# A change to a kernel

A Trainium2 kernel in raw Bass. Each change is traced through the code before it is run; then its result is given, and at the end why.

## The reference

~~~python
import numpy as np
import jax
import jax.numpy as jnp
def _softmax(x, axis=-1):
    return jax.nn.softmax(x, axis=axis)
def _gelu(x):
    return jax.nn.gelu(x, approximate=True)
def _silu(x):
    return jax.nn.silu(x)
def _sigmoid(x):
    return jax.nn.sigmoid(x)
def _layernorm(x, axis=-1, eps=1e-05):
    m = jnp.mean(x, axis=axis, keepdims=True)
    v = jnp.var(x, axis=axis, keepdims=True)
    return (x - m) / jnp.sqrt(v + eps)
def _scatter_add(tgt, idx, src, axis=0):
    return tgt.at[idx].add(src)
def _segment_sum(src, seg, n):
    return jax.ops.segment_sum(src, seg, n)
kernel_name = 'mk_adj_ffn_d1_adj_r2_43191f'
def setup_inputs(seed: int=0):
    np.random.seed(seed)
    _w = jnp.asarray
    def _rec_inputs():
        import jax
        import jax.numpy as jnp
        _gk = jax.random.key(seed)
        x = 7.22e-05 + 1 * jax.random.normal(jax.random.fold_in(_gk, 1), (2048, 256), jnp.float32)
        _a = jax.random.bernoulli(jax.random.fold_in(_gk, 2), 0.000976562, (2048, 2048))
        _a = jnp.logical_or(_a, jnp.eye(2048, dtype=bool))
        _af = _a.astype(jnp.float32)
        _af = _af * jax.random.uniform(jax.random.fold_in(_gk, 3), (2048, 2048), jnp.float32, 0.05, 1)
        adj = _af
        return (x, adj)
    x, adj = _rec_inputs()
    def _L0_gnn_setup():
        import jax, jax.numpy as jnp
        import numpy as np
        N = 8192
        F_IN = 256
        F_OUT = 256
        key = jax.random.key(seed)
        k = jax.random.split(key, 6)
        h = jax.random.normal(k[0], (N, F_IN), dtype=jnp.float32)
        adj = jax.random.uniform(k[1], (N, N), dtype=jnp.float32)
        W_neigh = jax.random.normal(k[2], (F_OUT, F_IN), dtype=jnp.float32) * (1.0 / np.sqrt(F_IN))
        b_neigh = jax.random.normal(k[3], (F_OUT,), dtype=jnp.float32) * 0.01
        W_self = jax.random.normal(k[4], (F_OUT, F_IN), dtype=jnp.float32) * (1.0 / np.sqrt(F_IN))
        b_self = jax.random.normal(k[5], (F_OUT,), dtype=jnp.float32) * 0.01
        return {'h': h, 'adj': adj, 'W_neigh': W_neigh, 'b_neigh': b_neigh, 'W_self': W_self, 'b_self': b_self}
    _L0_gnn_all = _L0_gnn_setup()
    _L0_gnn_in = {k: v for k, v in _L0_gnn_all.items() if k in ('W_neigh', 'b_neigh', 'W_self', 'b_self')}
    del _L0_gnn_all
    def _L0_ffn_setup():
        import jax, jax.numpy as jnp
        import numpy as np
        D_MODEL = 256
        N_EXPERTS = 8
        D_FF = 1024
        TOP_K = 2
        B, S = (2, 1024)
        key = jax.random.key(seed)
        ks = jax.random.split(key, 4)
        init = lambda k, shape, fan_in: jax.random.normal(k, shape, jnp.float32) / np.float32(np.sqrt(fan_in))
        return {'x': jax.random.normal(ks[0], (B, S, D_MODEL), jnp.float32), 'Wg': init(ks[1], (D_MODEL, N_EXPERTS), D_MODEL), 'bg': jnp.zeros((N_EXPERTS,), jnp.float32), 'W1': init(ks[2], (N_EXPERTS, D_MODEL, D_FF), D_MODEL), 'b1': jnp.zeros((N_EXPERTS, D_FF), jnp.float32), 'W2': init(ks[3], (N_EXPERTS, D_FF, D_MODEL), D_FF), 'b2': jnp.zeros((N_EXPERTS, D_MODEL), jnp.float32)}
    _L0_ffn_all = _L0_ffn_setup()
    _L0_ffn_in = {k: v for k, v in _L0_ffn_all.items() if k in ('Wg', 'bg', 'W1', 'b1', 'W2', 'b2')}
    del _L0_ffn_all
    return {'x': x, 'adj': adj, 'L0_gnn_W_neigh': _L0_gnn_in['W_neigh'], 'L0_gnn_b_neigh': _L0_gnn_in['b_neigh'], 'L0_gnn_W_self': _L0_gnn_in['W_self'], 'L0_gnn_b_self': _L0_gnn_in['b_self'], 'L0_ffn_Wg': _L0_ffn_in['Wg'], 'L0_ffn_bg': _L0_ffn_in['bg'], 'L0_ffn_W1': _L0_ffn_in['W1'], 'L0_ffn_b1': _L0_ffn_in['b1'], 'L0_ffn_W2': _L0_ffn_in['W2'], 'L0_ffn_b2': _L0_ffn_in['b2']}
def reference(x, adj, L0_gnn_W_neigh, L0_gnn_b_neigh, L0_gnn_W_self, L0_gnn_b_self, L0_ffn_Wg, L0_ffn_bg, L0_ffn_W1, L0_ffn_b1, L0_ffn_W2, L0_ffn_b2):
    import jax
    import jax.numpy as jnp
    def _L0_gnn_ref(h, adj, W_neigh, b_neigh, W_self, b_self):
        import jax, jax.numpy as jnp
        import numpy as np
        N = 8192
        F_IN = 256
        F_OUT = 256
        deg = jnp.sum(adj, axis=1, keepdims=True) + 1e-05
        adj_norm = adj / deg
        h_neigh = adj_norm @ h
        out = h_neigh @ W_neigh.T + b_neigh + h @ W_self.T + b_self
        return jax.nn.relu(out)
    def _L0_ffn_ref(x, Wg, bg, W1, b1, W2, b2):
        import jax, jax.numpy as jnp
        import numpy as np
        D_MODEL = 256
        N_EXPERTS = 8
        D_FF = 1024
        TOP_K = 2
        B, S = (2, 1024)
        b, s, d = x.shape
        xt = x.reshape(-1, d)
        logits = xt @ Wg + bg
        probs = jax.nn.softmax(logits, axis=-1)
        top_p, top_i = jax.lax.top_k(probs, TOP_K)
        top_p = top_p / top_p.sum(axis=-1, keepdims=True)
        T = xt.shape[0]
        combine = jnp.zeros((T, N_EXPERTS), x.dtype).at[jnp.arange(T)[:, None], top_i].add(top_p)
        h = jax.nn.relu(jnp.einsum('td,edf->etf', xt, W1) + b1[:, None, :])
        y = jnp.einsum('etf,efd->etd', h, W2) + b2[:, None, :]
        out = jnp.einsum('te,etd->td', combine, y)
        return out.reshape(b, s, d)
    x = x + _L0_gnn_ref(_layernorm(x, axis=-1), adj, L0_gnn_W_neigh, L0_gnn_b_neigh, L0_gnn_W_self, L0_gnn_b_self)
    x = x + _L0_ffn_ref(_layernorm(x, axis=-1)[None], L0_ffn_Wg, L0_ffn_bg, L0_ffn_W1, L0_ffn_b1, L0_ffn_W2, L0_ffn_b2)[0]
    return x
_drawn_inputs = setup_inputs
def setup_inputs(seed=0):
    import zlib
    import numpy as np
    out = dict(_drawn_inputs(seed))
    spreads = {'L0_ffn_bg': (0.0, 0.1), 'L0_ffn_b1': (0.0, 0.1), 'L0_ffn_b2': (0.0, 0.1)}
    factors = {'L0_gnn_b_neigh': 3.613, 'L0_gnn_b_self': 3.109}
    for name, (base, spread) in spreads.items():
        noise = np.random.default_rng([zlib.crc32(name.encode()), seed]).standard_normal(out[name].shape)
        drawn = base * np.exp(spread * noise) if base else spread * noise
        out[name] = jnp.asarray(drawn.astype(out[name].dtype))
    for name, factor in factors.items():
        out[name] = (out[name] * factor).astype(out[name].dtype)
    return out
~~~

## The kernel

This version passes the check below. Parts that the changes do not touch are left out, as marked.

~~~python
from contextlib import ExitStack
import concourse.bass as bass
from concourse import mybir
F32 = mybir.dt.float32
F32R = mybir.dt.float32r
BF16 = mybir.dt.bfloat16
I32 = mybir.dt.int32
U32 = mybir.dt.uint32
ALU = mybir.AluOpType
ACT = mybir.ActivationFunctionType
AX = mybir.AxisListType
Rows = bass.IndirectOffsetOnAxis
P = 128
# ... lines 14 to 20 stand in the diff
    T = N // P
    DC = D // P
    FC = F // P
    G1 = D + 2
    HALF = N // 2
    WW = DC * F + FC * D
    WCH = WW // 4
# ... lines 28 to 37 stand in the diff
        def sem(name):
            return ctx.enter_context(nc.semaphore(name))
        def sems(name, n=2):
            return [sem(f"{name}{j}") for j in range(n)]
        ident = sb("ident", [P, P])
        upper = sb("upper", [P, P], BF16)
# ... lines 44 to 49 stand in the diff
        bias_s = sb("bias_s", [P, D])
        bias = sb("bias", [P, D])
# ... lines 52 to 54 left out
        mv = sb("mv", [P, T, 2])
        ln = sb("ln", [P, 4, T])
        hn = sb("hn", [P, 2, D])
        adj_raw = sb("adj_raw", [P, 2, N])
        split = sb("split", [P, max(4 * WW, T * (G1 + D) + 4 * N)], F32R)
# ... lines 60 to 71 stand in the diff
        others = sb("others", [P, P], BF16)
        first_rows = sb("first_rows", [P, E], BF16)
# ... lines 74 to 104 stand in the diff
        y_c = sb("y_c", [P, 2, 2, D])
        g_hi = split[:, 0:T * G1].rearrange("p (t c) -> p t c", c=G1)
        g_lo = split[:, T * G1:T * G1 + T * D].rearrange("p (t c) -> p t c", c=D)
        def adj_split(b, part):
            at = T * (G1 + D) + (2 * b + part) * N
# ... lines 110 to 112 left out
        gw_raw = y_c[:].rearrange("p b j d -> p (b j d)").rearrange("p (c f) -> p c f", c=DC)
        gw_hi = h_hi[:, 0:FC // 2, :].rearrange("p a t -> p (a t)").rearrange("p (c f) -> p c f", c=DC)
        gw_lo = h_hi[:, FC // 2:FC, :].rearrange("p a t -> p (a t)").rearrange("p (c f) -> p c f", c=DC)
        bank = [ctx.enter_context(nc.psum_tensor(f"bank{j}", [P, 512], F32)) for j in range(8)]
# ... lines 117 to 125 stand in the diff
        hn_ready, ht_ps, ht_hi, ht_lo = sem("hn_ready"), sem("ht_ps"), sem("ht_hi"), sem("ht_lo")
        gs_ps, g_hi_ready, g_done = sem("gs_ps"), sem("g_hi_ready"), sem("g_done")
        adj_in = sems("adj_in")
# ... lines 129 to 152 stand in the diff
        CHOICE = 4
        LN2 = 8
        def settle(eng, name):
            eng.sem_inc(passed[name], 1)
        def last_of(eng):
            eng.wait_ge(table_ready, 1)
            return eng.value_load(last_turn[0:1, 0:1], min_val=0, max_val=TURNS - 1)
        with nc.Block() as block:
            @block.sync
            def _(sp):
                x_v = x.rearrange("(t p) d -> p t d", p=P)
                for j in range(4):
                    sp.dma_start(x_sb[:, 4 * j:4 * j + 4, :], x_v[:, 4 * j:4 * j + 4, :]).then_inc(x_in[j], 16)
                sp.dma_start(gw_raw[:, :, 0:D], wn_t.rearrange("(c p) f -> p c f", p=P)).then_inc(gw_in, 16)
                sp.dma_start(gw_raw[:, :, D:2 * D], ws_t.rearrange("(c p) f -> p c f", p=P)).then_inc(gw_in, 16)
                sp.dma_start(bias_n[:], b_neigh[None, :].to_broadcast([P, D])).then_inc(bias_in, 16)
                sp.dma_start(bias_s[:], b_self[None, :].to_broadcast([P, D])).then_inc(bias_in, 16)
                sp.dma_start(wg_sb[:], wg.rearrange("(c p) e -> p c e", p=P)).then_inc(bias_in, 16)
# ... lines 171 to 178 stand in the diff
                for b in range(2):
                    sp.wait_ge(adj_lo, 2 * b + 2)
                    sp.dma_start(adj_raw[:, b, :], adj_t[2 + b]).then_inc(adj_in[b], 16)
# ... lines 182 to 188 stand in the diff
                        sp.wait_ge(adj_lo, 4 * k + 2 * b + 6)
# ... lines 190 to 200 stand in the diff
                    sp.dma_start(w_raw[:, b, :], w12[bass.ds(e, 1)].rearrange("a p n -> (a p) n")).then_inc(w_in[b], 16)
                def hold(s, value):
                    sp.wait_ge(s, value)
# ... lines 204 to 233 stand in the diff
                with sp.Fori(1, TURNS) as k:
                    with sp.If(k < last + 1):
                        for b in range(2):
                            ahead(2 * k + b, b)
                for j in range(2):
# ... lines 239 to 255 stand in the diff
                pool.iota(thr[:], [[SLOT, 8]], base=0, channel_multiplier=0, allow_small_or_imprecise_dtypes=True)
# ... lines 257 to 327 stand in the diff
                act.activation(warm[:, 0:1], ones[:, 0:1], ACT.Sqrt)
                act.wait_ge(gw_in, 32)
# ... lines 330 to 332 left out
                def rows_high(i, b):
                    act.wait_ge(ht_ps, i + 1)
                    act.activation(zt[:, 2 * D * b:2 * D * b + D], bank[b][:, 0:D], ACT.Copy).then_inc(ht_hi, 1)
# ... lines 336 to 379 left out
                def high_w(b, c, k):
                    act.wait_ge(w_in[b], 16 * k + 16)
                    cols = slice(c * WCH, c * WCH + WCH)
                    act.activation(w_split(b, 0)[:, cols], w_raw[:, b, cols], ACT.Copy).then_inc(w_hi_ready, 1)
                def high_z(s):
# ... lines 385 to 394 stand in the diff
                    if not isinstance(s, int) or s >= 1:
# ... lines 396 to 429 left out
                last = last_of(act)
# ... lines 431 to 436 left out
            def _(dve):
# ... lines 438 to 442 left out
                for j in range(4):
                    dve.wait_ge(x_in[j], 16)
                    for t in range(4 * j, 4 * j + 4):
                        last = dve.bn_stats(stats[:, t, :], x_sb[:, t, :])
# ... lines 447 to 450 left out
                for t in range(T - 4, T):
                    last = dve.bn_aggr(mv[:, t, :], stats[:, t, :])
# ... lines 453 to 502 left out
                dve.wait_ge(consts, 2)
                def pick(i, b, step):
                    if step > 0:
                        dve.wait_ge(route, CHOICE * i + step)
                    if step == 0:
                        dve.wait_ge(logit_ps, i + 1)
# ... lines 509 to 546 stand in the diff
                        pick(i - 2, b, 0)
                    after(2)
# ... lines 549 to 560 stand in the diff
                        pick(i - 2, b, 2)
                    if lows:
                        low(i + 2, b, 0, k + 1)
                    after(3)
                    dve.bn_stats(stats[:, 0, :], x1[:, b, :]).then_inc(dve_own, 1)
# ... lines 566 to 574 left out
                    dve.reciprocal(sm[:, 5:6], sm[:, 4:5]).then_inc(dve_own, 1)
                    after(5)
                    dve.scalar_tensor_tensor(out=sm[:, 6:7], in0=sm[:, 5:6], scalar=-0.5, in1=sm[:, 5:6],
                                             op0=ALU.mult, op1=ALU.mult).then_inc(dve_own, 1)
                    after(6)
                    dve.scalar_tensor_tensor(out=sm[:, 7:8], in0=mv[:, 0, 1:2], scalar=EPS, in1=sm[:, 6:7],
                                             op0=ALU.add, op1=ALU.mult).then_inc(dve_own, 1)
                    after(7)
# ... lines 583 to 628 stand in the diff
                    dve.tensor_tensor(w_split(b, 1)[:, cols], w_raw[:, b, cols], w_split(b, 0)[:, cols],
                                      ALU.subtract).then_inc(w_lo_ready, 1)
                def low_z(s):
                    dve.wait_ge(zt_hi_ready, s + 1)
                    dve.tensor_tensor(zt[:, 2 * D:4 * D], bank[6][:], zt[:, 0:2 * D], ALU.subtract).then_inc(zt_lo_ready, 1)
                def slot(s, b):
# ... lines 635 to 645 stand in the diff
                        dve.wait_ge(hid_relu, RELUS[-1] * s + RELUS[q])
# ... lines 647 to 651 left out
                        dve.tensor_tensor(h_lo[:, 2 * q:2 * q + 2, :].rearrange("p a t -> p (a t)"), raw, hi,
                                          ALU.subtract).then_inc(hid_lo, 1)
# ... lines 654 to 669 left out
                last = last_of(dve)
# ... lines 671 to 675 left out
            def _(pe):
                pe.wait_ge(consts, 2)
                def rows_t(i, b):
# ... lines 679 to 681 left out
                    for c in range(DC):
                        last = pe.transpose(bank[b][:, c * P:c * P + P], hn[:, b, c * P:c * P + P], ident[:])
                    last.then_inc(ht_ps, 1)
                def products(out_ap, terms):
                    for n, (o, w, m) in enumerate(terms):
                        last = pe.matmul(o, w, m, start=(n == 0), stop=(n == len(terms) - 1), skip_group_check=True)
# ... lines 688 to 711 left out
                def aggregate(b, j0, j1):
                    hi, lo = adj_split(b, 0), adj_split(b, 1)
                    for j in range(j0, j1):
                        jj = slice(j * P, j * P + P)
                        pe.matmul(bank[b][:, 0:G1], hi[:, jj], g_hi[:, j, :], start=(j == 0), stop=False, skip_group_check=True)
                        pe.matmul(bank[b][:, 0:D], hi[:, jj], g_lo[:, j, :], start=False, stop=False, skip_group_check=True)
# ... lines 718 to 729 stand in the diff
                    if not isinstance(i, int) or i >= 1:
                        pe.wait_ge(route, CHOICE * i - CHOICE + 1)
                    for c in range(DC):
                        last = pe.matmul(bank[7][:, 0:E], ztf[:, c * P:c * P + P], wg_sb[:, c, :], start=(c == 0), stop=(c == DC - 1))
                    last.then_inc(logit_ps, 1)
                def ranks(i, b):
                    if isinstance(i, int) and i == 0:
                        pe.matmul(bank[5][:, 0:E], ones[:], first_rows[:], start=True, stop=True, skip_group_check=True)
                    else:
                        pe.wait_ge(hot_used, i)
                        pe.matmul(bank[5][:, 0:E], others[:], mask[:, 1 - b, :], start=False, stop=True, skip_group_check=True)
# ... lines 741 to 753 stand in the diff
                        logits(i - 2)
                    aggregate(b, T // 2, T - 2)
                    if back >= 3:
# ... lines 757 to 771 stand in the diff
                pe.wait_ge(hot_used, T)
# ... lines 773 to 780 stand in the diff
                        for c in range(DC):
                            last = pe.transpose(bank[6][:, c * SLOT + j * P:c * SLOT + j * P + P], zg[:, b, j, c * P:c * P + P], ident[:])
                    last.then_inc(zt_ps, 1)
                def slot(s, b, k):
# ... lines 785 to 788 left out
                    for q in range(NQ):
                        if not isinstance(s, int) or s >= 1:
                            pe.wait_ge(hid_relu, RELUS[-1] * (s - 1) + RELUS[q])
                        for c in range(2):
# ... lines 793 to 798 left out
                            last = products(o, terms)
# ... lines 800 to 804 left out
                    for j in range(2):
                        o = bank[b][:, j * D:j * D + D]
                        t = slice(j * P, j * P + P)
                        for c in range(FC):
# ... lines 809 to 813 left out
                            last = pe.matmul(o, h_lo[:, c, t], w_hi[:, d], start=False, stop=(c == FC - 1), skip_group_check=True)
# ... lines 815 to 818 left out
                last = last_of(pe)
# ... lines 820 to 853 left out
~~~

## The check

Each version is built for the chip and then run in the instruction-level simulator with its race detector on. The run must end, and the outputs must be finite and agree with the reference within bounds. A version can fail by a data race, a semaphore race, a deadlock, NaN or inf, wrong values, a read of memory that it has not written, or a refusal by the build. The simulator fills memory that was never written with NaN and refuses most reads of bytes that still belong to an earlier tile.

## Change 1, to the kernel above

~~~diff
--- before.py
+++ after.py
@@ -14,7 +14,7 @@
 EPS = 1e-5
 TOPK = 2
 SLOT = 2 * P
-NOWHERE = 1 << 20
+NOWHERE = float(1 << 20)
 def gnn_moe_kernel(nc, x, adj_t, wn_t, ws_t, b_neigh, b_self, wg, bg, w12, b1_t, b2, out):
     N, D = x.shape
     E, F = b1_t.shape[0], b1_t.shape[1] * b1_t.shape[2]
@@ -28,10 +28,12 @@
     SLOTS = (TOPK * N + E * SLOT - 1) // SLOT
     TURNS = (SLOTS + 1) // 2
     NS = 2 * TURNS + 2
-    PAIR_ROWS = E * N + SLOT
-    assert T % 2 == 0 and DC == 2 and FC % 2 == 0 and WCH == F
-    z_rows = nc.dram_tensor("z_rows", (N, D), F32, kind="Internal").ap()
-    pairs = nc.dram_tensor("pairs", (PAIR_ROWS, 4), F32, kind="Internal").ap()
+    RING = 4
+    RW = D + 4
+    TOKEN, DROP, FIRST = D, D + 1, D + 2
+    assert T % RING == 0 and T >= 3 * RING and DC == 2 and FC % 2 == 0 and WCH == F
+    CAP = N + SLOT
+    rows = nc.dram_tensor("rows", (E * CAP, RW), F32, kind="Internal").ap()
     with ExitStack() as ctx:
         def sb(name, shape, dt=F32):
             return ctx.enter_context(nc.sbuf_tensor(name, shape, dt))
@@ -44,6 +46,7 @@
         ones = sb("ones", [P, P], BF16)
         iota_e = sb("iota_e", [P, E])
         tokens = sb("tokens", [P, T], I32)
+        row_no = sb("row_no", [P, 2])
         wg_sb = sb("wg_sb", [P, DC, E])
         bg_sb = sb("bg_sb", [P, E])
         bias_n = sb("bias_n", [P, D])
@@ -60,12 +63,12 @@
         zt = sb("zt", [P, 4 * D], F32R)
         x1 = sb("x1", [P, 2, D])
         xt = sb("xt", [P, D])
-        z = sb("z", [P, 2, D])
+        zr = sb("zr", [P, RING, RW])
         ztf = sb("ztf", [P, D])
         sm = sb("sm", [P, 16])
         lg = sb("lg", [P, E])
         top = sb("top", [P, 2, 8])
-        top_i = sb("top_i", [P, 8], U32)
+        top_i = sb("top_i", [P, 2, 8], U32)
         hot = sb("hot", [P, TOPK, E])
         hot_pos = sb("hot_pos", [P, TOPK, E])
         mask = sb("mask", [P, 2, E], BF16)
@@ -74,31 +77,34 @@
         base0 = sb("base0", [P, E])
         eps = sb("eps", [P, 1])
         warm = sb("warm", [P, 2])
-        slot_i = sb("slot_i", [P, 2, TOPK], I32)
-        pair = sb("pair", [P, 2, TOPK, 4])
-        fill = sb("fill", [P, PAIR_ROWS // P, 4])
-        thr = sb("thr", [1, 8])
-        tri = sb("tri", [1, E, E])
-        iota_s = sb("iota_s", [1, NS])
-        tb8 = sb("tb8", [1, 2, E, E])
-        cnt = sb("cnt", [1, 3, E])
-        ge = sb("ge", [1, 2, NS, E])
-        tab_f = sb("tab_f", [1, 4, NS])
-        tab = sb("tab", [1, 2, NS], I32)
-        turn_slot = sb("turn_slot", [1, TURNS])
-        used = sb("used", [1, TURNS])
-        last_f = sb("last_f", [1, 1])
-        last_turn = sb("last_turn", [1, 1], I32)
+        slot_i = sb("slot_i", [P, RING, TOPK], I32)
+        thr = sb("thr", [P, 8])
+        tri = sb("tri", [P, E, E])
+        iota_s = sb("iota_s", [P, NS])
+        tb8 = sb("tb8", [P, 2, E, E])
+        cnt = sb("cnt", [P, 3, E])
+        ends = sb("ends", [P, 2, E])
+        ge = sb("ge", [P, 3, NS, E])
+        tab_f = sb("tab_f", [P, 6, NS])
+        past = sb("past", [P, NS, 2], I32)
+        zeros = sb("zeros", [P, RW])
+        fill_at = sb("fill_at", [1, E], I32)
+        past_f = sb("past_f", [P, NS, 2])
+        tab = sb("tab", [P, 2, NS], I32)
+        turn_slot = sb("turn_slot", [P, TURNS])
+        used = sb("used", [P, TURNS])
+        last_f = sb("last_f", [P, 1])
+        last_turn = sb("last_turn", [P, 1], I32)
         w_raw = sb("w_raw", [P, 2, WW])
         b1_sb = sb("b1_sb", [P, 2, FC])
         b2_sb = sb("b2_sb", [P, 2, D])
-        slot_pair = sb("slot_pair", [P, 2, 2, 4])
         kept = sb("kept", [P, 2, 2], I32)
-        zg = sb("zg", [P, 2, 2, D])
+        zg = sb("zg", [P, 2, 2, RW])
         h_raw = sb("h_raw", [P, 2, 2 * SLOT])
         h_hi = sb("h_hi", [P, FC, SLOT], F32R)
         h_lo = sb("h_lo", [P, FC, SLOT], F32R)
-        ex = sb("ex", [P, 2, 2])
+        ex = sb("ex", [P, 2])
+        num = sb("num", [P, 2])
         den = sb("den", [P, 2])
         coef = sb("coef", [P, 2, 2])
         y_b = sb("y_b", [P, 2 * D])
@@ -117,9 +123,7 @@
         x_in = sems("x_in", 4)
         gw_in, bias_in = sem("gw_in"), sem("bias_in")
         consts = sem("consts")
-        fill_ready = sem("fill_ready")
         ones_ready = sem("ones_ready")
-        fill_out = sem("fill_out")
         dve_own = sem("dve_own")
         var_all, std_all = sem("var_all"), sem("std_all")
         gw_split = sem("gw_split")
@@ -129,24 +133,26 @@
         adj_hi, adj_lo = sem("adj_hi"), sem("adj_lo")
         acc_done, acc_read = sem("acc_done"), sem("acc_read")
         var_ready, std_ready, z_ready = sem("var_ready"), sem("std_ready"), sem("z_ready")
-        x1_out, z_out = sems("x1_out"), sems("z_out")
+        x1_out = sems("x1_out")
         zt_r_ps, zt_r_sb, logit_ps = sem("zt_r_ps"), sem("zt_r_sb"), sem("logit_ps")
         mask_ready, rank_ps, slot_ready = sem("mask_ready"), sem("rank_ps"), sem("slot_ready")
         route = sem("route")
         hot_used = sem("hot_used")
-        pair_ready = sem("pair_ready")
-        pair_out = [sems(f"pair_out{b}_") for b in range(2)]
+        tail_ready = sem("tail_ready")
+        row_out = [sems(f"row_out{r}_") for r in range(RING)]
         table_own = sem("table_own")
         table_ready = sem("table_ready")
-        w_in, b_in, pair_in = sems("w_in"), sems("b_in"), sems("pair_in")
+        fill_ready = sem("fill_ready")
+        first_fill, fill_out = sem("first_fill"), sem("fill_out")
+        past_ready = sem("past_ready")
+        w_in, b_in, row_in = sems("w_in"), sems("b_in"), sems("row_in")
         w_hi_ready, w_lo_ready = sem("w_hi_ready"), sem("w_lo_ready")
-        z_got = [sems(f"z_got{b}_") for b in range(2)]
         zt_ps, zt_hi_ready, zt_lo_ready = sem("zt_ps"), sem("zt_hi_ready"), sem("zt_lo_ready")
         hid_ps, hid_relu, hid_hi, hid_lo = sem("hid_ps"), sem("hid_relu"), sem("hid_hi"), sem("hid_lo")
         ex_ready, coef_step = sem("ex_ready"), sem("coef_step")
         y_ps, y_biased, y_ready = sem("y_ps"), sem("y_biased"), sem("y_ready")
         y_added = sems("y_added")
-        idx_kept = sem("idx_kept")
+        kept_ready = sem("kept_ready")
         passed = {e: sem(f"passed_{e}") for e in ("sp", "pool", "dve")}
         NQ = FC // 2
         RELUS = [2 + 6 * (q // 2) + 4 * (q % 2) for q in range(NQ)]
@@ -171,8 +177,6 @@
                 sp.dma_start(bg_sb[:], bg[None, :].to_broadcast([P, E])).then_inc(bias_in, 16)
                 for b in range(2):
                     sp.dma_start(adj_raw[:, b, :], adj_t[b]).then_inc(adj_in[b], 16)
-                sp.wait_ge(fill_ready, 2)
-                sp.dma_start(pairs.rearrange("(p r) w -> p r w", p=P), fill[:]).then_inc(fill_out, 16)
                 sp.dma_start(w_raw[:, 0, :], w12[0]).then_inc(w_in[0], 16)
                 sp.dma_start(b1_sb[:, 0, :], b1_t[0]).then_inc(b_in[0], 16)
                 sp.dma_start(b2_sb[:, 0, :], b2[0:1, :].to_broadcast([P, D])).then_inc(b_in[0], 16)
@@ -182,7 +186,6 @@
                 def store(i, b):
                     sp.wait_ge(z_ready, i + 1)
                     sp.dma_start(out[bass.ds(i * P, P), :], x1[:, b, :]).then_inc(x1_out[b], 16)
-                    sp.dma_start(z_rows[bass.ds(i * P, P), :], z[:, b, :]).then_inc(z_out[b], 16)
                 with sp.Fori(0, T // 2 - 2) as k:
                     for b in range(2):
                         store(2 * k + b, b)
@@ -190,11 +193,14 @@
                         sp.dma_start(adj_raw[:, b, :], adj_t[bass.ds(2 * k + b + 4, 1)].rearrange("a p n -> (a p) n")).then_inc(adj_in[b], 16)
                 for i in range(T - 4, T):
                     store(i, i % 2)
-                def load_pairs(b, at):
-                    rows = pairs[bass.ds(at, SLOT), :].rearrange("(j p) w -> p j w", p=P)
-                    sp.dma_start(slot_pair[:, b, :, :], rows).then_inc(pair_in[b], 16)
+                def load_rows(b, at):
+                    sp.dma_start(zg[:, b, :, :], rows[bass.ds(at, SLOT), :].rearrange("(j p) w -> p j w", p=P)).then_inc(row_in[b], 16)
                 def first_row(s):
-                    return sp.value_load(tab[0:1, 1, bass.ds(s, 1)], min_val=0, max_val=E * N)
+                    return sp.value_load(tab[0:1, 1, bass.ds(s, 1)], min_val=0, max_val=E * CAP - SLOT)
+                def fill_after(e, done):
+                    at = sp.value_load(fill_at[0:1, e:e + 1], min_val=0, max_val=E * CAP - SLOT)
+                    sp.dma_start(rows[bass.ds(at, SLOT), :].rearrange("(j p) w -> p j w", p=P),
+                                 zeros[:, None, :].to_broadcast([P, 2, RW])).then_inc(done, 16)
                 def expert(s):
                     return sp.value_load(tab[0:1, 0, bass.ds(s, 1)], min_val=0, max_val=E - 1)
                 def load_weights(b, e):
@@ -204,30 +210,28 @@
                     settle(sp, "sp")
                 def ahead(s, b):
                     hold(w_lo_ready, 4 * s + 4)
-                    if isinstance(s, int) and s == 0:
-                        gathered(1)
                     load_weights(b, expert(s + 2))
                     hold(zt_ps, s + 1)
-                    hold(idx_kept, s + 1)
-                    hold(ex_ready, s + 1)
-                    load_pairs(b, first_row(s + 2))
+                    hold(kept_ready, s + 1)
+                    hold(coef_step, 3 * s + 3)
+                    load_rows(b, first_row(s + 2))
                     if not isinstance(s, int) or s >= 1:
                         hold(y_biased, s)
                     e = expert(s + 1)
                     sp.dma_start(b1_sb[:, 1 - b, :], b1_t[bass.ds(e, 1)].rearrange("a p n -> (a p) n")).then_inc(b_in[1 - b], 16)
                     sp.dma_start(b2_sb[:, 1 - b, :], b2[bass.ds(e, 1), :].to_broadcast([P, D])).then_inc(b_in[1 - b], 16)
-                for b in range(2):
+                sp.wait_ge(fill_ready, 1)
+                fill_after(0, first_fill)
+                for r in range(RING):
                     for c in range(TOPK):
-                        sp.wait_ge(pair_out[b][c], 16 * T // 2)
-                load_pairs(0, 0)
-                sp.wait_ge(table_ready, 1)
-                load_pairs(1, first_row(1))
+                        sp.wait_ge(row_out[r][c], 16 * T // RING)
+                sp.wait_ge(first_fill, 16)
+                load_rows(0, 0)
+                for e in range(1, E):
+                    fill_after(e, fill_out)
                 last = last_of(sp)
-                def gathered(b):
-                    for j in range(2):
-                        sp.wait_ge(z_got[b][j], 16)
-                    settle(sp, "sp")
-                gathered(0)
+                sp.wait_ge(fill_out, 16 * (E - 1))
+                load_rows(1, first_row(1))
                 load_weights(1, expert(1))
                 for s in range(2):
                     ahead(s, s)
@@ -239,17 +243,16 @@
                     hold(y_added[j], 32 * last + 32)
                 hold(b_in[0], 32 * last + 64)
                 hold(w_in[1], 16 * last + 32)
+                hold(row_in[1], 16 * last + 32)
                 for j in range(2):
-                    hold(z_got[1][j], 16 * last + 32)
                     sp.wait_ge(x1_out[j], 16 * T // 2)
             @block.gpsimd
             def _(pool):
                 pool.memset(ones[:], 1.0).then_inc(ones_ready, 1)
-                pool.memset(ident[:], 0.0).then_inc(fill_ready, 1)
+                pool.memset(ident[:], 0.0)
                 pool.memset(upper[:], 1.0)
-                pool.memset(fill[:], 0.0)
-                pool.memset(pair[:], 0.0)
-                pool.memset(zg[:], 0.0)
+                pool.memset(zr[:], 0.0)
+                pool.memset(zeros[:], 0.0)
                 pool.memset(tri[:], 1.0)
                 pool.memset(g_hi[:, :, D:D + 1].bitcast(F32), 1.0)
                 pool.memset(g_hi[:, :, D + 1:D + 2].bitcast(F32), 0.0)
@@ -257,71 +260,56 @@
                 pool.iota(iota_s[:], [[1, NS]], base=0, channel_multiplier=0, allow_small_or_imprecise_dtypes=True)
                 pool.iota(turn_slot[:], [[2, TURNS]], base=0, channel_multiplier=0, allow_small_or_imprecise_dtypes=True)
                 pool.iota(iota_e[:], [[1, E]], base=0, channel_multiplier=0, allow_small_or_imprecise_dtypes=True)
-                pool.iota(base0[:], [[N, E]], base=0, channel_multiplier=0, allow_small_or_imprecise_dtypes=True)
-                pool.iota(first_rows[:], [[N // P, E]], base=0, channel_multiplier=0, allow_small_or_imprecise_dtypes=True)
+                pool.iota(base0[:], [[CAP, E]], base=0, channel_multiplier=0, allow_small_or_imprecise_dtypes=True)
+                pool.iota(first_rows[:], [[CAP // P, E]], base=0, channel_multiplier=0, allow_small_or_imprecise_dtypes=True)
                 pool.memset(others[:], 1.0)
                 pool.memset(eps[:], EPS)
+                pool.iota(row_no[:], [[P, 2]], base=0, channel_multiplier=1, allow_small_or_imprecise_dtypes=True)
                 pool.iota(tokens[:], [[P, T]], base=0, channel_multiplier=1).then_inc(consts, 1)
                 pool.wait_ge(consts, 1)
-                pool.memset(fill[:, :, 0:1].bitcast(I32), NOWHERE).then_inc(fill_ready, 1)
                 pool.affine_select(ident[:], ident[:], [[-1, P]], ALU.not_equal, 1.0, base=0, channel_multiplier=1)
                 pool.affine_select(upper[:], upper[:], [[1, P]], ALU.is_gt, 0.0, base=0, channel_multiplier=-1)
                 pool.affine_select(others[:], others[:], [[-1, P]], ALU.is_ge, 0.0, base=0, channel_multiplier=1)
                 pool.affine_select(tri[:], tri[:], [[1, E], [-1, E]], ALU.is_ge, 0.0, base=0, channel_multiplier=0)
                 pool.memset(thr[:, 0:1], -1.0).then_inc(consts, 1)
-                pool.wait_ge(fill_out, 16)
-                def scatter(i, b, k):
+                def scatter(i, r, k):
+                    b = r % 2
                     pool.wait_ge(mask_ready, i + 1)
                     for c in range(TOPK):
-                        pool.wait_ge(pair_out[b][c], 16 * k)
-                    t0 = top[:, b, 0:1]
-                    pool.tensor_copy(pair[:, b, :, 0:1].bitcast(I32), tokens[:, None, bass.ds(i, 1)].to_broadcast([P, TOPK, 1]))
-                    pool.tensor_tensor(pair[:, b, :, 1], top[:, b, 1:2].to_broadcast([P, TOPK]), t0.to_broadcast([P, TOPK]), ALU.subtract)
-                    pool.tensor_tensor(pair[:, b, :, 2], top[:, b, 0:TOPK], t0.to_broadcast([P, TOPK]), ALU.subtract).then_inc(pair_ready, 1)
-                    pool.wait_ge(pair_ready, i + 1)
+                        pool.wait_ge(row_out[r][c], 16 * k)
+                    pool.tensor_copy(zr[:, r, TOKEN:TOKEN + 1].bitcast(I32), tokens[:, bass.ds(i, 1)])
+                    pool.tensor_copy(zr[:, r, FIRST:FIRST + 1], top_i[:, b, 0:1])
+                    pool.tensor_tensor(zr[:, r, DROP:DROP + 1], top[:, b, 1:2], top[:, b, 0:1], ALU.subtract).then_inc(tail_ready, 1)
+                    pool.wait_ge(tail_ready, i + 1)
                     pool.wait_ge(slot_ready, i + 1)
                     settle(pool, "pool")
                     for c in range(TOPK):
-                        pool.indirect_dma_start(pairs, Rows(slot_i[:, b, c:c + 1], 0), pair[:, b, c, :],
-                                                None).then_inc(pair_out[b][c], 16)
-                with pool.Fori(0, T // 2) as k:
-                    for b in range(2):
-                        scatter(2 * k + b, b, k)
+                        pool.indirect_dma_start(rows, Rows(slot_i[:, r, c:c + 1], 0), zr[:, r, :],
+                                                None).then_inc(row_out[r][c], 16)
+                with pool.Fori(0, T // RING) as k:
+                    for r in range(RING):
+                        scatter(RING * k + r, r, k)
                 for b in range(2):
-                    pool.wait_ge(z_out[b], 16 * T // 2)
                     pool.wait_ge(x1_out[b], 16 * T // 2)
-                def gather(s, b, k):
-                    pool.wait_ge(pair_in[b], 16 * k + 16)
-                    if not isinstance(s, int) or s >= 2:
-                        pool.wait_ge(zt_ps, s - 1)
-                    settle(pool, "pool")
-                    for j in range(2):
-                        pool.indirect_dma_start(zg[:, b, j, :], None, z_rows, Rows(slot_pair[:, b, j, 0:1].bitcast(I32), 0),
-                                                bounds_check=N - 1, oob_is_err=False).then_inc(z_got[b][j], 16)
-                def keep(b):
-                    pool.tensor_copy(kept[:, b, :, None], slot_pair[:, b, :, 0:1].bitcast(I32)).then_inc(idx_kept, 1)
-                def add(s, b):
+                def add(s, b, k):
+                    pool.wait_ge(row_in[b], 16 * k + 16)
+                    pool.tensor_tensor(kept[:, b, None, :], zg[:, b, None, :, TOKEN].bitcast(I32), past[:, bass.ds(s, 1), :],
+                                       ALU.add).then_inc(kept_ready, 1)
                     for j in range(2):
                         pool.wait_ge(y_added[j], 16 * s)
-                    settle(pool, "pool")
-                    keep(1 - b)
-                    pool.wait_ge(idx_kept, s + 1)
+                    pool.wait_ge(kept_ready, s + 1)
                     pool.wait_ge(y_ready, 2 * s + 2)
                     settle(pool, "pool")
                     for j in range(2):
                         pool.indirect_dma_start(out, Rows(kept[:, b, j:j + 1], 0), y_c[:, b, j, :], None,
                                                 bounds_check=N - 1, oob_is_err=False,
                                                 compute_op=ALU.add).then_inc(y_added[j], 16)
-                for b in range(2):
-                    gather(b, b, 0)
-                    if b == 0:
-                        keep(b)
                 last = last_of(pool)
+                pool.wait_ge(past_ready, 1)
                 with pool.Fori(0, TURNS) as k:
                     with pool.If(k < last + 1):
                         for b in range(2):
-                            gather(2 * k + b + 2, b, k + 1)
-                            add(2 * k + b, b)
+                            add(2 * k + b, b, k)
             @block.scalar
             def _(act):
                 act.wait_ge(ones_ready, 1)
@@ -385,10 +373,10 @@
                     act.wait_ge(zt_ps, s + 1)
                     act.activation(zt[:, 0:2 * D], bank[6][:], ACT.Copy).then_inc(zt_hi_ready, 1)
                 def slot(s, b, k):
-                    act.wait_ge(pair_in[b], 16 * k + 16)
+                    act.wait_ge(row_in[b], 16 * k + 16)
                     if not isinstance(s, int) or s >= 1:
                         act.wait_ge(coef_step, 3 * s)
-                    act.activation(ex[:], slot_pair[:, b, :, 1:3], ACT.Exp).then_inc(ex_ready, 1)
+                    act.activation(ex[:], zg[:, b, :, DROP], ACT.Exp).then_inc(ex_ready, 1)
                     act.wait_ge(b_in[b], 32 * k + 32)
                     if not isinstance(s, int) or s >= 1:
                         act.wait_ge(y_ps, s)
@@ -509,38 +497,41 @@
                         dve.tensor_tensor(lg[:], bank[7][:, 0:E], bg_sb[:], ALU.add).then_inc(route, 1)
                     if step == 1:
                         if not isinstance(i, int) or i >= 2:
-                            dve.wait_ge(pair_ready, i - 1)
+                            dve.wait_ge(tail_ready, i - 1)
                         settle(dve, "dve")
                         dve.max(top[:, b, :], lg[:]).then_inc(route, 1)
                     if step == 2:
                         settle(dve, "dve")
-                        dve.max_index(top_i[:], top[:, b, :], lg[:]).then_inc(route, 1)
+                        dve.max_index(top_i[:, b, :], top[:, b, :], lg[:]).then_inc(route, 1)
                     if step == 3:
                         dve.tensor_tensor(hot[:], iota_e[:, None, :].to_broadcast([P, TOPK, E]),
-                                          top_i[:, 0:TOPK, None].to_broadcast([P, TOPK, E]), ALU.is_equal).then_inc(route, 1)
+                                          top_i[:, b, 0:TOPK, None].to_broadcast([P, TOPK, E]), ALU.is_equal).then_inc(route, 1)
                     if step == 4:
                         dve.tensor_tensor(mask[:, b, :], hot[:, 0, :], hot[:, 1, :], ALU.add).then_inc(mask_ready, 1)
-                def place(i, b, k, step):
+                def place(i, r, k, step):
                     if step == 0:
                         dve.wait_ge(rank_ps, i + 1)
                         dve.tensor_tensor(hot_pos[:], hot[:], bank[5][:, None, 0:E].to_broadcast([P, TOPK, E]),
                                           ALU.mult).then_inc(hot_used, 1)
                     if step == 1:
-                        if not isinstance(i, int) or i >= 2:
+                        if not isinstance(i, int) or i >= RING:
                             for c in range(TOPK):
-                                dve.wait_ge(pair_out[b][c], 16 * k)
+                                dve.wait_ge(row_out[r][c], 16 * k)
                         dve.wait_ge(hot_used, i + 1)
                         with nc.allow_low_precision(reason="row numbers, exact in float32 and as integers"):
-                            dve.tensor_reduce(slot_i[:, b, :], hot_pos[:], AX.X, ALU.add).then_inc(slot_ready, 1)
-                def turn(i, b, k, choose=True, placed=True, lows=True):
+                            dve.tensor_reduce(slot_i[:, r, :], hot_pos[:], AX.X, ALU.add).then_inc(slot_ready, 1)
+                def turn(i, r, k4, choose=True, placed=True, lows=True):
+                    b, k = r % 2, 2 * k4 + r // 2
                     def after(n, plain=False):
                         dve.wait_ge(dve_own, LN2 * i + first + n)
                         if plain:
                             settle(dve, "dve")
+                    def placing(step):
+                        place(i - 3, (r + 1) % RING, k4 if r == 3 else k4 - 1, step)
                     dve.wait_ge(acc_done, i + 1)
                     dve.tensor_scalar(sm[:, 0:1], bank[b][:, D:D + 1], EPS, None, ALU.add).then_inc(dve_own, 1)
                     if placed:
-                        place(i - 3, 1 - b, k + b - 2, 0)
+                        placing(0)
                     after(1)
                     dve.reciprocal(sm[:, 1:2], sm[:, 0:1]).then_inc(dve_own, 1)
                     if choose:
@@ -549,12 +540,11 @@
                     dve.scalar_tensor_tensor(out=xt[:, None, :], in0=bank[b][:, None, 0:D], scalar=sm[:, 1:2],
                                              in1=self_sb[:, bass.ds(i, 1), :], op0=ALU.mult, op1=ALU.add).then_inc(acc_read, 1)
                     if placed:
-                        place(i - 3, 1 - b, k + b - 2, 1)
+                        placing(1)
                     if choose:
                         pick(i - 2, b, 1)
                     dve.wait_ge(acc_read, i + 1)
                     dve.wait_ge(x1_out[b], 16 * k)
-                    dve.wait_ge(z_out[b], 16 * k)
                     dve.scalar_tensor_tensor(out=x1[:, b, None, :], in0=xt[:, None, :], scalar=0.0, in1=x_sb[:, bass.ds(i, 1), :],
                                              op0=ALU.max, op1=ALU.add).then_inc(dve_own, 1)
                     if choose:
@@ -583,46 +573,60 @@
                     dve.scalar_tensor_tensor(out=sm[:, 8:9], in0=sm[:, 7:8], scalar=1.5, in1=sm[:, 5:6],
                                              op0=ALU.add, op1=ALU.mult).then_inc(dve_own, 1)
                     after(8)
-                    dve.tensor_scalar(z[:, b, :], x1[:, b, :], mv[:, 0, 0:1], sm[:, 8:9], ALU.subtract,
+                    if not isinstance(i, int) or i >= RING:
+                        for c in range(TOPK):
+                            dve.wait_ge(row_out[r][c], 16 * k4)
+                    dve.tensor_scalar(zr[:, r, 0:D], x1[:, b, :], mv[:, 0, 0:1], sm[:, 8:9], ALU.subtract,
                                       ALU.mult).then_inc(z_ready, 1)
-                for i in range(4):
-                    turn(i, i % 2, i // 2, choose=i >= 2, placed=i >= 3)
-                with dve.Fori(2, T // 2 - 1) as k:
-                    for b in range(2):
-                        turn(2 * k + b, b, k)
-                for i in (T - 2, T - 1):
-                    turn(i, i % 2, T // 2 - 1, lows=False)
+                for i in range(RING):
+                    turn(i, i, 0, choose=i >= 2, placed=i >= 3)
+                with dve.Fori(1, T // RING - 1) as k:
+                    for r in range(RING):
+                        turn(RING * k + r, r, k)
+                for i in range(T - RING, T):
+                    turn(i, i % RING, T // RING - 1, lows=i < T - 2)
                 for i in (T - 3, T - 2, T - 1):
                     if i > T - 3:
                         for step in range(5):
                             pick(i, i % 2, step)
                     for step in range(2):
-                        place(i, i % 2, i // 2, step)
+                        place(i, i % RING, i // RING, step)
                 tn = [0]
                 def tlink(ins):
                     tn[0] += 1
                     ins.then_inc(table_own, 1)
                     dve.wait_ge(table_own, tn[0])
-                r0 = slice(0, 1)
                 dve.wait_ge(rank_ps, T + 1)
-                tlink(dve.tensor_tensor(cnt[:, 0, :], bank[5][r0, 0:E], base0[r0, :], ALU.subtract))
-                tlink(dve.tensor_tensor(tb8[:, 0], cnt[:, 0, :, None].to_broadcast([1, E, E]), thr[:, None, :].to_broadcast([1, E, 8]), ALU.is_gt))
+                dve.tensor_copy(fill_at[:], bank[5][0:1, 0:E]).then_inc(fill_ready, 1)
+                tlink(dve.tensor_tensor(cnt[:, 0, :], bank[5][:, 0:E], base0[:], ALU.subtract))
+                tlink(dve.tensor_tensor(tb8[:, 0], cnt[:, 0, :, None].to_broadcast([P, E, E]), thr[:, None, :].to_broadcast([P, E, 8]), ALU.is_gt))
                 tlink(dve.tensor_reduce(cnt[:, 1, :], tb8[:, 0], AX.X, ALU.add))
-                tlink(dve.tensor_tensor(tb8[:, 1], tri[:], cnt[:, 1, None, :].to_broadcast([1, E, E]), ALU.mult))
+                tlink(dve.tensor_tensor(tb8[:, 1], tri[:], cnt[:, 1, None, :].to_broadcast([P, E, E]), ALU.mult))
                 tlink(dve.tensor_reduce(cnt[:, 2, :], tb8[:, 1], AX.X, ALU.add))
-                dve.tensor_tensor(used[:], turn_slot[:], cnt[:, 2, E - 1:E].to_broadcast([1, TURNS]), ALU.is_lt)
-                tlink(dve.tensor_tensor(ge[:, 0], iota_s[:, :, None].to_broadcast([1, NS, E]), cnt[:, 2, None, :].to_broadcast([1, NS, E]), ALU.is_ge))
+                dve.tensor_tensor(used[:], turn_slot[:], cnt[:, 2, E - 1:E].to_broadcast([P, TURNS]), ALU.is_lt)
+                tlink(dve.tensor_tensor(ge[:, 0], iota_s[:, :, None].to_broadcast([P, NS, E]), cnt[:, 2, None, :].to_broadcast([P, NS, E]), ALU.is_ge))
                 dve.tensor_reduce(last_f[:], used[:], AX.X, ALU.add)
                 dve.tensor_reduce(tab_f[:, 0, :], ge[:, 0], AX.X, ALU.add)
-                tlink(dve.tensor_tensor(ge[:, 1], ge[:, 0], cnt[:, 1, None, :].to_broadcast([1, NS, E]), ALU.mult))
+                tlink(dve.tensor_tensor(ge[:, 1], ge[:, 0], cnt[:, 1, None, :].to_broadcast([P, NS, E]), ALU.mult))
                 tlink(dve.tensor_reduce(tab_f[:, 1, :], ge[:, 1], AX.X, ALU.add))
                 tlink(dve.tensor_tensor(tab_f[:, 2, :], iota_s[:], tab_f[:, 1, :], ALU.subtract))
                 tlink(dve.tensor_scalar(tab_f[:, 2, :], tab_f[:, 2, :], float(SLOT), None, ALU.mult))
-                tlink(dve.scalar_tensor_tensor(out=tab_f[:, 3, :], in0=tab_f[:, 0, :], scalar=float(N), in1=tab_f[:, 2, :],
+                tlink(dve.scalar_tensor_tensor(out=tab_f[:, 3, :], in0=tab_f[:, 0, :], scalar=float(CAP), in1=tab_f[:, 2, :],
                                                op0=ALU.mult, op1=ALU.add))
                 dve.tensor_scalar(last_turn[:], last_f[:], -1.0, None, ALU.add)
                 dve.tensor_scalar(tab[:, 0, :], tab_f[:, 0, :], float(E - 1), None, ALU.min)
-                dve.tensor_scalar(tab[:, 1, :], tab_f[:, 3, :], float(E * N), None, ALU.min).then_inc(table_ready, 1)
+                dve.scalar_tensor_tensor(out=tab[:, 1, :], in0=tab_f[:, 0, :], scalar=float(E), in1=tab_f[:, 3, :],
+                                         op0=ALU.is_lt, op1=ALU.mult).then_inc(table_ready, 1)
+                dve.tensor_copy(ends[:, 0, :], bank[5][:, 0:E])
+                tlink(dve.memset(ends[:, 1, E - 1:E], -NOWHERE))
+                tlink(dve.tensor_tensor(ends[:, 1, 0:E - 1], ends[:, 0, 1:E], ends[:, 0, 0:E - 1], ALU.subtract))
+                tlink(dve.tensor_tensor(ge[:, 2], ge[:, 0], ends[:, 1, None, :].to_broadcast([P, NS, E]), ALU.mult))
+                tlink(dve.tensor_reduce(tab_f[:, 4, :], ge[:, 2], AX.X, ALU.add))
+                tlink(dve.scalar_tensor_tensor(out=tab_f[:, 5, :], in0=tab_f[:, 4, :], scalar=ends[:, 0, 0:1], in1=tab_f[:, 3, :],
+                                               op0=ALU.add, op1=ALU.subtract))
+                tlink(dve.tensor_tensor(past_f[:], row_no[:, None, :].to_broadcast([P, NS, 2]),
+                                        tab_f[:, 5, :, None].to_broadcast([P, NS, 2]), ALU.is_ge))
+                dve.tensor_scalar(past[:], past_f[:], NOWHERE, None, ALU.mult).then_inc(past_ready, 1)
                 def low_w(b, c, s):
                     dve.wait_ge(w_hi_ready, 4 * s + c + 1)
                     cols = slice(c * WCH, c * WCH + WCH)
@@ -635,11 +639,13 @@
                     dve.wait_ge(ex_ready, s + 1)
                     if not isinstance(s, int) or s >= 2:
                         dve.wait_ge(y_ready, 2 * s - 2)
-                    dve.tensor_scalar(den[:], ex[:, :, 0], 1.0, None, ALU.add).then_inc(coef_step, 1)
+                    dve.scalar_tensor_tensor(out=num[:], in0=zg[:, b, :, FIRST], scalar=tab_f[:, 0, bass.ds(s, 1)], in1=ex[:],
+                                             op0=ALU.is_equal, op1=ALU.max)
+                    dve.tensor_scalar(den[:], ex[:], 1.0, None, ALU.add).then_inc(coef_step, 1)
                     dve.wait_ge(coef_step, 3 * s + 1)
                     dve.reciprocal(den[:], den[:]).then_inc(coef_step, 1)
                     dve.wait_ge(coef_step, 3 * s + 2)
-                    dve.tensor_tensor(coef[:, b, :], den[:], ex[:, :, 1], ALU.mult).then_inc(coef_step, 1)
+                    dve.tensor_tensor(coef[:, b, :], den[:], num[:], ALU.mult).then_inc(coef_step, 1)
                     if not isinstance(s, int) or s >= 1:
                         low_w(1 - b, 0, s + 1)
                     for q in range(NQ):
@@ -718,12 +724,12 @@
                         last = pe.matmul(bank[b][:, 0:G1], lo[:, jj], g_hi[:, j, :], start=False, stop=(j == T - 1),
                                          skip_group_check=True)
                     return last
-                def transpose_z(i, b):
+                def transpose_z(i, r):
                     pe.wait_ge(z_ready, i + 1)
                     if not isinstance(i, int) or i >= 1:
                         pe.wait_ge(zt_r_sb, i)
                     for c in range(DC):
-                        last = pe.transpose(bank[6][:, c * P:c * P + P], z[:, b, c * P:c * P + P], ident[:])
+                        last = pe.transpose(bank[6][:, c * P:c * P + P], zr[:, r, c * P:c * P + P], ident[:])
                     last.then_inc(zt_r_ps, 1)
                 def logits(i):
                     pe.wait_ge(zt_r_sb, i + 1)
@@ -741,13 +747,14 @@
                     pe.wait_ge(mask_ready, i + 1)
                     pe.matmul(bank[5][:, 0:E], upper[:], mask[:, b, :], start=False, stop=True,
                               skip_group_check=True).then_inc(rank_ps, 1)
-                def tile(i, b, back=3):
+                def tile(i, r, back=3):
+                    b = r % 2
                     pe.wait_ge(adj_lo, 2 * i + 1)
                     if back >= 2:
                         pe.wait_ge(acc_read, i - 1)
                     aggregate(b, 0, T // 4)
                     if back >= 2:
-                        transpose_z(i - 2, b)
+                        transpose_z(i - 2, (r + 2) % RING)
                     aggregate(b, T // 4, T // 2)
                     pe.wait_ge(adj_lo, 2 * i + 2)
                     if back >= 2:
@@ -757,15 +764,15 @@
                         ranks(i - 3, 1 - b)
                     aggregate(b, T - 2, T).then_inc(acc_done, 1)
                 pe.wait_ge(g_done, T)
-                for i in range(4):
-                    tile(i, i % 2, back=i)
-                with pe.Fori(2, T // 2) as k:
-                    for b in range(2):
-                        tile(2 * k + b, b)
-                transpose_z(T - 2, 0)
+                for i in range(RING):
+                    tile(i, i, back=i)
+                with pe.Fori(1, T // RING) as k:
+                    for r in range(RING):
+                        tile(RING * k + r, r)
+                transpose_z(T - 2, RING - 2)
                 ranks(T - 3, 1)
                 logits(T - 2)
-                transpose_z(T - 1, 1)
+                transpose_z(T - 1, RING - 1)
                 logits(T - 1)
                 ranks(T - 2, 0)
                 ranks(T - 1, 1)
@@ -773,8 +780,7 @@
                 pe.matmul(bank[5][:, 0:E], others[:], mask[:, 1, :], start=False, stop=True,
                           skip_group_check=True).then_inc(rank_ps, 1)
                 def transpose_slot(s, b, k):
-                    for j in range(2):
-                        pe.wait_ge(z_got[b][j], 16 * k + 16)
+                    pe.wait_ge(row_in[b], 16 * k + 16)
                     if not isinstance(s, int) or s >= 1:
                         pe.wait_ge(zt_lo_ready, s)
                     for j in range(2):
~~~

### Trace

**Step 1. Hunks in order.**
- `NOWHERE` becomes a float.
- `z_rows` and `pairs` go. `rows` [E*CAP, 260] comes, with CAP = 2304, RING = 4, and TOKEN/DROP/FIRST at columns 256/257/258.
- SBUF: `z` becomes `zr` [P,4,260]. `top_i` gains a parity and `slot_i` a ring. The tables go from 1 to P partitions. `ends`, `past`, `past_f`, `zeros`, `fill_at`, `row_no`, `num` are new. `fill`, `pair`, `slot_pair` go.
- Semaphores: `tail_ready`, `row_out`, `first_fill`, `past_ready`, `row_in`, `kept_ready` replace `pair_*`, `z_out`, `z_got`, `idx_kept`.
- SP: the early fill goes. Zero fills after each expert's rows and direct row loads come.
- Pool: whole rows are scattered, there is no gather, and `kept` is an integer add.
- ACT: `ex` reads DROP of `zg`.
- DVE: turns go by four, `zr` waits on `row_out`, and there are new table steps and `num`.
- PE: turns go by four, and `transpose_slot` waits on `row_in`.

**Step 2. Row numbers.** `first_rows` holds e*18, at most 126, exact in BF16. The ones matmul gives 128*18*e = 2304e, equal to `base0`. A token adds a rank of at most 2047, so expert e stays within its CAP rows. The maximum `fill_at` is 2304e+2048 = (e+1)*CAP-256, which fits `max_val=E * CAP - SLOT`.

**Step 3. Is every loaded row written?** `thr` is -1, 256, ..., 1792, so a count of 0 or 256 gives one slot and 257 gives two. A slot starts at 256m past the base and ends before count+256. Scatter covers the first count rows and the fill covers the next 256. Column 259 of `zr` comes from `pool.memset(zr[:], 0.0)`, so scattered rows are whole. Unused slots have `tab_f[:,0]` = 8, so `is_lt` gives 0 and row 0 of `rows` is loaded, also written. NaN from DRAM is excluded.

**Step 4. Order of fills and loads.** `fill_after(0, first_fill)` is issued on `fill_ready`, when scatter(15) may still be in flight. The scatters write below count_0 or in other experts' regions, and the fill starts at count_0, so no bytes are shared. `load_rows(0, 0)` follows all `row_out` at 16*4 = 64 and `first_fill` 16. The fills of experts 1 to 7 start at row 2304 or later, clear of rows 0..255. `load_rows(1, ...)` follows `fill_out` at 16*7 = 112, the full sum of the seven DMAs. `zeros` was memset before `consts`, which DVE awaited before `fill_ready`.

**Step 5. The ring on DVE.** Turn i=4 (r=0, k4=1) gives b=0, k=2, and x1_out[0] ≥ 32 covers tiles 0 and 2. `placing` does tile 1 in ring slot 1 with k=0, a trivial wait. At i=7, r=3, it places tile 4 in slot 0 with k=1 and waits 16, which is scatter 0. At i=11 it places tile 8 with k=2. Turns 12..15 are unrolled, with `lows` for 12 and 13 only, as i<14 asks. The tail places 13 in slot 1 with k=3 and waits 48, scatters 1, 5 and 9.

**Step 6. Can the new `zr` wait deadlock?** Turn i waits at its end for scatter i-4. That needs slot_ready i-3, from place(i-4) in turn i-1, and mask i-4 from turn i-2. Both are earlier. place(i-3) needs `rank_ps`, which `ranks(i-3, 1-b)` gives in PE tile i before `acc_done`. Turn 4 waits `row_out[0]` ≥ 16, supplied by tile 0's place in turn 3. No cycle.

**Step 7. Overwrite of `zr`.** Its readers are the two scatters, PE's transpose and Pool's tail. Scatter i follows `mask_ready`, which follows `logit_ps` and so the transpose of tile i. Hence `row_out` also orders PE's read. `slot_ready` i+1 comes from DVE after its own `z_ready` i+1, so the scatter sees the normalised columns. PE uses `(r + 2) % RING` for i-2, and 2 and 3 for tiles 14 and 15.

**Step 8. `top` and `top_i`.** Pool reads both after `mask_ready`. DVE's pick(i) waits `tail_ready` ≥ i-1, the tail of tile i-2, before it rewrites either parity. `tail_ready` rides on the last of three Pool instructions, all on the same partitions. Each core runs its own share in turn, so the cross-core warning of the Trainium skill's GPSIMD Engine Reference does not bite. `tensor_copy` turns the uint index into a float, which matches `tab_f[:, 0]`.

**Step 9. The table.** `ge` marks ended experts. The sum of end differences plus `ends[0]` is the current expert's end. Minus `tab_f[:,3]` it is the number of valid rows in the slot, and `row_no` = p+128j is compared with it. With all eight ended, -2^20 makes the result negative, so every row is past. Padding has token 0, so `kept` becomes 2^20 and is skipped by the bounds check. All float values are below 2^24. Each dependent step is behind `tlink`. The memset's increment follows the `ends` copy on the same in-order engine.

**Step 10. Bank 5 after `table_ready`.** `dve.tensor_copy(ends[:, 0, :], bank[5]...)` follows the increment that frees PE from `last_of(pe)`. Could PE overwrite bank 5 for the hidden layer first? The choice of bank and the waits sit in left-out lines. The slot's low parts come from DVE's `low_z`, later in DVE's queue than this copy, and a hidden product built on them must follow. The printed lines show no earlier PE write to bank 5. This place stays a residual risk.

**Step 11. Slot coefficients.** `ex` = exp(second - first), and `num` is max(is first, ex). As ex ≤ 1, this gives 1 for the first choice and ex for the second, and 1/(1+ex) scales it, the renormalised softmax. `num` is complete before `coef_step` 3s+2, since DVE is FIFO and later instructions carry the increments. ACT waits `coef_step` 3s before it rewrites `ex`.

**Step 12. Reuse of `zg`.** PE is covered by `zt_ps` s+1, Pool by `kept_ready` s+1, and ACT and DVE by `coef_step` 3s+3, all before `load_rows` for s+2. These also show that every waiter on `row_in[b]` has passed before its next increment. The final `row_in[1]` is 16*(last+2) = 16*last+32, as written.

**Step 13. `kept` is now written before the `y_added` wait of add(s).** Its last reader is the scatter of s-2. add(s-1) waited `y_added` ≥ 16*(s-1), which includes scatter s-2. Closed. The integer add has both inputs and output int32, which the same GPSIMD page gives as exact.

**Step 14. Deadlock in the slot phase.** `kept_ready` s+1 now needs Pool through add(s-1), hence y_ready 2s from slot s-1. That slot's rows and weights were loaded by ahead(s-3). Prefetches of s came from ahead(s-2), which needs only slot s-3 finished and the coefficients of s-2. Nothing points forward.

**Step 15. Space and operands.** Growth is 2112 + 1040 + 832 + about 840 bytes, less about 2200, so some 2.6 KB. The printed buffers, with the hidden ones taken at their natural size, come to about 206,000 of about 212,800 bytes. `tab_f[:, 0, bass.ds(s, 1)]` is a [P,1] float pointer scalar at a register offset. The Trainium skill does not forbid it.

**Step 16. Weighing.** No fault was found. The riskiest new access is the zero fill beside live scatters, closed by disjoint rows and `sp.wait_ge(first_fill, 16)`. The late bank 5 read comes next. The forecast is a pass.

Verdict before the run: it passes the check (chance of passing: 77 in 100).

### Result

The version passed the check. It also gave the right result on a Trainium2 chip.

## Why change 1 passed

A near version produced NaN or inf:

~~~text
NonfiniteError: rows has 58500 nan elements, 87.890625%
~~~

From that version to this one (the hunks that bear on the fault; 7 others are left out):

~~~diff
--- before.py
+++ after.py
@@ -33,5 +33,6 @@
     TOKEN, DROP, FIRST = D, D + 1, D + 2
     assert T % RING == 0 and T >= 3 * RING and DC == 2 and FC % 2 == 0 and WCH == F
-    rows = nc.dram_tensor("rows", (E * N + SLOT, RW), F32, kind="Internal").ap()
+    CAP = N + SLOT
+    rows = nc.dram_tensor("rows", (E * CAP, RW), F32, kind="Internal").ap()
     with ExitStack() as ctx:
         def sb(name, shape, dt=F32):
@@ -86,5 +87,8 @@
         ge = sb("ge", [P, 3, NS, E])
         tab_f = sb("tab_f", [P, 6, NS])
-        past = sb("past", [P, NS, 2])
+        past = sb("past", [P, NS, 2], I32)
+        zeros = sb("zeros", [P, RW])
+        fill_at = sb("fill_at", [1, E], I32)
+        past_f = sb("past_f", [P, NS, 2])
         tab = sb("tab", [P, 2, NS], I32)
         turn_slot = sb("turn_slot", [P, TURNS])
@@ -139,4 +143,6 @@
         table_own = sem("table_own")
         table_ready = sem("table_ready")
+        fill_ready = sem("fill_ready")
+        first_fill, fill_out = sem("first_fill"), sem("fill_out")
         past_ready = sem("past_ready")
         w_in, b_in, row_in = sems("w_in"), sems("b_in"), sems("row_in")
@@ -191,5 +197,9 @@
                     sp.dma_start(zg[:, b, :, :], rows[bass.ds(at, SLOT), :].rearrange("(j p) w -> p j w", p=P)).then_inc(row_in[b], 16)
                 def first_row(s):
-                    return sp.value_load(tab[0:1, 1, bass.ds(s, 1)], min_val=0, max_val=E * N)
+                    return sp.value_load(tab[0:1, 1, bass.ds(s, 1)], min_val=0, max_val=E * CAP - SLOT)
+                def fill_after(e, done):
+                    at = sp.value_load(fill_at[0:1, e:e + 1], min_val=0, max_val=E * CAP - SLOT)
+                    sp.dma_start(rows[bass.ds(at, SLOT), :].rearrange("(j p) w -> p j w", p=P),
+                                 zeros[:, None, :].to_broadcast([P, 2, RW])).then_inc(done, 16)
                 def expert(s):
                     return sp.value_load(tab[0:1, 0, bass.ds(s, 1)], min_val=0, max_val=E - 1)
@@ -211,11 +221,16 @@
                     sp.dma_start(b1_sb[:, 1 - b, :], b1_t[bass.ds(e, 1)].rearrange("a p n -> (a p) n")).then_inc(b_in[1 - b], 16)
                     sp.dma_start(b2_sb[:, 1 - b, :], b2[bass.ds(e, 1), :].to_broadcast([P, D])).then_inc(b_in[1 - b], 16)
+                sp.wait_ge(fill_ready, 1)
+                fill_after(0, first_fill)
                 for r in range(RING):
                     for c in range(TOPK):
                         sp.wait_ge(row_out[r][c], 16 * T // RING)
+                sp.wait_ge(first_fill, 16)
                 load_rows(0, 0)
-                sp.wait_ge(table_ready, 1)
+                for e in range(1, E):
+                    fill_after(e, fill_out)
+                last = last_of(sp)
+                sp.wait_ge(fill_out, 16 * (E - 1))
                 load_rows(1, first_row(1))
-                last = last_of(sp)
                 load_weights(1, expert(1))
                 for s in range(2):
@@ -238,4 +253,5 @@
                 pool.memset(upper[:], 1.0)
                 pool.memset(zr[:], 0.0)
+                pool.memset(zeros[:], 0.0)
                 pool.memset(tri[:], 1.0)
                 pool.memset(g_hi[:, :, D:D + 1].bitcast(F32), 1.0)
@@ -245,11 +261,10 @@
                 pool.iota(turn_slot[:], [[2, TURNS]], base=0, channel_multiplier=0, allow_small_or_imprecise_dtypes=True)
                 pool.iota(iota_e[:], [[1, E]], base=0, channel_multiplier=0, allow_small_or_imprecise_dtypes=True)
-                pool.iota(base0[:], [[N, E]], base=0, channel_multiplier=0, allow_small_or_imprecise_dtypes=True)
-                pool.iota(first_rows[:], [[N // P, E]], base=0, channel_multiplier=0, allow_small_or_imprecise_dtypes=True)
+                pool.iota(base0[:], [[CAP, E]], base=0, channel_multiplier=0, allow_small_or_imprecise_dtypes=True)
+                pool.iota(first_rows[:], [[CAP // P, E]], base=0, channel_multiplier=0, allow_small_or_imprecise_dtypes=True)
                 pool.memset(others[:], 1.0)
                 pool.memset(eps[:], EPS)
                 pool.iota(row_no[:], [[P, 2]], base=0, channel_multiplier=1, allow_small_or_imprecise_dtypes=True)
-                pool.iota(tokens[:], [[P, T]], base=0, channel_multiplier=1,
-                          allow_small_or_imprecise_dtypes=True).then_inc(consts, 1)
+                pool.iota(tokens[:], [[P, T]], base=0, channel_multiplier=1).then_inc(consts, 1)
                 pool.wait_ge(consts, 1)
                 pool.affine_select(ident[:], ident[:], [[-1, P]], ALU.not_equal, 1.0, base=0, channel_multiplier=1)
@@ -579,4 +598,5 @@
                     dve.wait_ge(table_own, tn[0])
                 dve.wait_ge(rank_ps, T + 1)
+                dve.tensor_copy(fill_at[:], bank[5][0:1, 0:E]).then_inc(fill_ready, 1)
                 tlink(dve.tensor_tensor(cnt[:, 0, :], bank[5][:, 0:E], base0[:], ALU.subtract))
                 tlink(dve.tensor_tensor(tb8[:, 0], cnt[:, 0, :, None].to_broadcast([P, E, E]), thr[:, None, :].to_broadcast([P, E, 8]), ALU.is_gt))
@@ -592,9 +612,10 @@
                 tlink(dve.tensor_tensor(tab_f[:, 2, :], iota_s[:], tab_f[:, 1, :], ALU.subtract))
                 tlink(dve.tensor_scalar(tab_f[:, 2, :], tab_f[:, 2, :], float(SLOT), None, ALU.mult))
-                tlink(dve.scalar_tensor_tensor(out=tab_f[:, 3, :], in0=tab_f[:, 0, :], scalar=float(N), in1=tab_f[:, 2, :],
+                tlink(dve.scalar_tensor_tensor(out=tab_f[:, 3, :], in0=tab_f[:, 0, :], scalar=float(CAP), in1=tab_f[:, 2, :],
                                                op0=ALU.mult, op1=ALU.add))
                 dve.tensor_scalar(last_turn[:], last_f[:], -1.0, None, ALU.add)
                 dve.tensor_scalar(tab[:, 0, :], tab_f[:, 0, :], float(E - 1), None, ALU.min)
-                dve.tensor_scalar(tab[:, 1, :], tab_f[:, 3, :], float(E * N), None, ALU.min).then_inc(table_ready, 1)
+                dve.scalar_tensor_tensor(out=tab[:, 1, :], in0=tab_f[:, 0, :], scalar=float(E), in1=tab_f[:, 3, :],
+                                         op0=ALU.is_lt, op1=ALU.mult).then_inc(table_ready, 1)
                 dve.tensor_copy(ends[:, 0, :], bank[5][:, 0:E])
                 tlink(dve.memset(ends[:, 1, E - 1:E], -NOWHERE))
~~~

The easiest break is a slot that its expert does not fill. Slots are read in 256-row blocks by `load_rows`, while the scatters write only as many rows as the expert has tokens.

The message counts 58500 NaN elements, 87.890625%. One load reads 256 * 260 = 66560 elements, and 58500 / 260 = 225 rows. So 31 rows of that slot had been written. The message does not name the slot; a partly filled last slot of an expert is likely.

The near version has no `fill_after`, so nothing writes those rows. Here `fill_at` takes each expert's end row from bank 5, and 256 rows of `zeros` go there. `sp.wait_ge(first_fill, 16)` stands before `load_rows(0, 0)`, and `sp.wait_ge(fill_out, 16 * (E - 1))` before the other loads.

`CAP = N + SLOT` keeps each fill inside its expert's region, even for 2048 tokens. The near version's spacing of `N` could not hold such a fill. The near version also clamped unused slots to row `E * N`, which nothing wrote; `op0=ALU.is_lt, op1=ALU.mult` sends them to row 0.

The deciding rule is in the check's terms and the message: DRAM never written is NaN, and reading it fails.

The trace in hindsight. The forecast was right. Step 3 decided it: scatter covers the first count rows and the fill the next 256, with unused slots sent to row 0. Step 4 added the waits and the disjoint rows. Recounted, two steps have a slip that does not change the forecast. Step 7 calls Pool's tail a reader of `zr`, but its three instructions write columns TOKEN, FIRST and DROP of `zr`, and they follow the `row_out` waits in `scatter`. Step 14 lets all prefetches of slot s come from ahead(s-2), but `b1_sb` and `b2_sb` of slot s are loaded by ahead(s-1), whose holds need no later slot.

Step 10 rested on left-out lines for when PE next writes bank 5. The result shows no race reported there in the simulator and a right result on the chip; the ordering itself is still not shown by a printed line. Step 15's total of about 206,000 bytes took hidden buffers at a guessed size, and the successful build settles that they fit. Its register-offset pointer scalar was also accepted and gave right values.

To carry over. When a gather by index becomes a fixed-size block load from a scattered DRAM buffer, count the rows the scatters leave unwritten in each block, unused blocks included. Then find the fill that writes them, its room, and the full semaphore count awaited before the load.
